# A change to a kernel

A Trainium2 kernel in Tile. Each change is traced through the code before it is run; then its result is given, and at the end why.

## The inputs

From the reference program:

~~~python
kernel_name = 'mk_gnn_preln_d4_gnn_r8_9f9e7b'
~~~

The reference program's inputs, by name, type and shape:

~~~text
x: float32 [512, 512]
src: int32 [16384]
dst: int32 [16384]
L0_gnn_Wq: float32 [512, 512]
L0_gnn_bq: float32 [512]
L0_gnn_Wk: float32 [512, 512]
L0_gnn_bk: float32 [512]
L0_gnn_Wv: float32 [512, 512]
L0_gnn_bv: float32 [512]
L0_gnn_Wo: float32 [512, 512]
L0_gnn_bo: float32 [512]
L0_gnn_W1: float32 [512, 1024]
L0_gnn_b1: float32 [1024]
L0_gnn_W2: float32 [1024, 512]
L0_gnn_b2: float32 [512]
L0_gnn_g1: float32 [512]
L0_gnn_be1: float32 [512]
L0_gnn_g2: float32 [512]
L0_gnn_be2: float32 [512]
L1_gnn_wc: float32 [512, 512]
L1_gnn_wn: float32 [512, 512]
L1_gnn_bias: float32 [512]
L2_gnn_gate_W: float32 [512, 4]
L2_gnn_gate_b: float32 [4]
L2_gnn_Wl: float32 [4, 2, 512, 512]
L2_gnn_bl: float32 [4, 2, 512]
L2_gnn_Wr: float32 [4, 2, 512, 512]
L3_gnn_W: float32 [512, 512]
L3_gnn_b: float32 [512]
~~~

## The kernel

This version passes the check below. Parts that the changes do not touch are left out, as marked.

~~~python
from contextlib import ExitStack
import concourse.bass as bass
import concourse.tile as tile
from concourse import mybir
from concourse.masks import make_identity
from concourse._compat import with_exitstack
F32 = mybir.dt.float32
F16 = mybir.dt.float16
BF16 = mybir.dt.bfloat16
R = mybir.dt.float32r
I32 = mybir.dt.int32
AF = mybir.ActivationFunctionType
ALU = mybir.AluOpType
AX = mybir.AxisListType
PSUM = bass.MemoryType.PSUM
P = 128
N = 512
D = 512
E = 16384
NB = N // P
KB = D // P
H = 8
HD = D // H
FF = 2 * D
FB = FF // P
NX = 4
NCH = E // P
# ... lines 28 to 33 stand in the diff
    x, src, dst, Wq, bq, Wk, bk, Wv, bv, Wo, bo, W1, b1, W2, b2, g1, be1, g2, be2,
    wc, wn, bias1, gate_W, gate_b, Wl, bl, Wr, W3, b3, out,
):
    nc = tc.nc
    const = ctx.enter_context(tc.tile_pool(name="const", bufs=1))
    wpool = ctx.enter_context(tc.tile_pool(name="wpool", bufs=5))
    bcp = ctx.enter_context(tc.tile_pool(name="bcp", bufs=6))
    small = ctx.enter_context(tc.tile_pool(name="small", bufs=4))
    rows = ctx.enter_context(tc.tile_pool(name="rows", bufs=2))
    ps_mm = tc.alloc_tile_pool(name="ps_mm", bufs=2, space=PSUM)
    ps_lo = tc.alloc_tile_pool(name="ps_lo", bufs=2, space=PSUM)
    ps_sc = tc.alloc_tile_pool(name="ps_sc", bufs=1, space=PSUM)
    banks = [(ps_mm, "mm"), (ps_mm, "mm"), (ps_lo, "lo")]
    taken = [0]
    def bank(name):
        pool, tag = banks[taken[0] % len(banks)]
        taken[0] += 1
        return pool.tile([P, 512], F32, tag=tag, name=name)
    nc.scalar.preload_act_table_set("natural_log_exp_and_others")
    sd_i = const.tile([P, 2, NCH], I32, name="sd_i")
    xs = const.tile([P, NB, D], F32, name="xs")
# ... lines 55 to 59 left out
    BQ, BK, B1, BL, G1, BE1 = 0, 4, 8, 16, 32, 36
    def load_vecs():
        at = 0
# ... lines 63 to 72 left out
        t = bcp.tile([P, 512], F32, tag="bc", name=name)
# ... lines 74 to 76 left out
    wq = load_w(Wq, "wq", nc.scalar)
# ... lines 78 to 88 left out
    g1_b, be1_b = load_bc(g1, "g1_b"), load_bc(be1, "be1_b")
    w1 = [load_w(W1[:, i * 512:(i + 1) * 512], f"w1_{i}") for i in range(2)]
    w2 = [load_w(W2[i * 512:(i + 1) * 512, :], f"w2_{i}") for i in range(2)]
    b2_b, g2_b, be2_b = load_bc(b2, "b2_b"), load_bc(g2, "g2_b"), load_bc(be2, "be2_b")
    ones = const.tile([P, 1], F32, name="ones")
    nc.vector.memset(ones, 1.0)
    iota_h = const.tile([P, M], F16, name="iota_h")
    iota8 = const.tile([P, P, 8], F16, name="iota8")
    with tc.tile_pool(name="iotap", bufs=1) as iotap:
        iota8_i = iotap.tile([P, P, 8], I32, name="iota8_i")
        nc.gpsimd.iota(iota8_i, pattern=[[1, P], [0, 8]], base=0, channel_multiplier=0)
        nc.vector.tensor_copy(iota8, iota8_i)
        iota_i = iotap.tile([P, M], I32, name="iota_i")
        nc.gpsimd.iota(iota_i, pattern=[[1, M]], base=0, channel_multiplier=0)
# ... lines 103 to 105 left out
    minus_r = const.tile([P, P], R, name="minus_r")
    nc.vector.tensor_scalar(minus_r, ident, -1.0, None, op0=ALU.mult)
    ones_f = const.tile([P, P], F32, name="ones_f")
    nc.vector.memset(ones_f, 1.0)
    ones_r = const.tile([P, P], R, name="ones_r")
    nc.vector.tensor_copy(ones_r, ones_f)
    tri_i = const.tile([P, NX, NX], I32, name="tri_i")
    nc.gpsimd.iota(tri_i, pattern=[[1, NX], [-1, NX]], base=0, channel_multiplier=0)
    tri = const.tile([P, NX, NX], F32, name="tri")
    nc.vector.tensor_scalar(tri, tri_i, 0.0, None, op0=ALU.is_gt)
    h = const.tile([P, NB, D], F32, name="h")
    hT = const.tile([P, KB, N], F32, name="hT")
# ... lines 118 to 123 left out
    def rsqrt_end(ve, r0, n, name):
# ... lines 125 to 127 left out
        nc.vector.tensor_scalar(t, t, -0.5, 1.5, op0=ALU.mult, op1=ALU.add)
        rs = small.tile([P, n], F32, tag=f"rs{n}", name=f"rs_{name}")
        nc.vector.tensor_mul(rs, t, r0)
        return rs
    def stats_begin(some, name):
        n = len(some)
        mv = small.tile([P, n, 2], F32, tag=f"mv{n}", name=f"mv_{name}")
        for i, row in enumerate(some):
            st = small.tile([P, 6], F32, tag="st", name=f"st_{name}_{i}")
            nc.vector.bn_stats(st, row)
            nc.vector.bn_aggr(mv[:, i, :], st)
        ve = small.tile([P, n], F32, tag=f"ve{n}", name=f"ve_{name}")
        nc.vector.tensor_scalar(ve, mv[:, :, 1], EPS, None, op0=ALU.add)
        return mv, rsqrt_begin(ve, n, name)
    def stats_end(begun):
        return begun[0], rsqrt_end(*begun[1])
    def stats(some, name):
        return stats_end(stats_begin(some, name))
    def norm_relu_begin(blocks, name):
        mv, begun = stats_begin([xs[:, b, :] for b in blocks], f"{name}{blocks[0]}")
        ts = []
        for i, b in enumerate(blocks):
            t = rows.tile([P, D], F32, tag="r0", name=f"nr_{name}{b}")
            nc.vector.tensor_scalar(t, xs[:, b, :], mv[:, i, 0:1], 0.0, op0=ALU.subtract, op1=ALU.max)
            ts.append(t)
        return ts, begun
    def norm_relu_end(blocks, name, begun, first=None):
        rs = rsqrt_end(*begun[1])
        for i, b in enumerate(blocks):
            nc.scalar.activation(h[:, b, :], begun[0][i], AF.Copy, scale=rs[:, i:i + 1])
            if first is not None:
                nc.scalar.activation(first, begun[0][i], AF.Copy, scale=rs[:, i:i + 1])
    def norm_relu(blocks, name, first=None):
        norm_relu_end(blocks, name, norm_relu_begin(blocks, name), first)
    def turn(dst_t, src_t, b, name):
        p = bank(f"tp_{name}{b}")
        for k in range(KB):
            nc.tensor.transpose(p[:, k * P:(k + 1) * P], src_t[:, b, k * P:(k + 1) * P], ident)
        nc.scalar.copy(dst_t[:, :, b * P:(b + 1) * P], p.rearrange("p (k n) -> p k n", k=KB))
    def mm(p, pairs):
        for i, (a, c) in enumerate(pairs):
            nc.tensor.matmul(p, a, c, start=(i == 0), stop=(i == len(pairs) - 1))
    def blk(t, k, j):
        return t[:, k, j * P:(j + 1) * P]
    vecs = const.tile([P, 40], F32, name="vecs")
    ffp = tc.alloc_tile_pool(name="ffp", bufs=1)
    att = tc.alloc_tile_pool(name="att", bufs=1)
# ... lines 175 to 182 stand in the diff
    C = deg_p.tile([P, NB, N], R, name="C")
    ideg_b = deg_p.tile([P, N], F32, name="ideg_b")
    cnt = deg_p.tile([P, NB], F32, name="cnt")
    ct_p = tc.alloc_tile_pool(name="ct_p", bufs=1, side="right")
    CT = ct_p.tile([P, NB, N], R, name="CT")
    W = N // 2
    LEFT, RIGHT = slice(0, W), slice(W, N)
    def first_norm(blocks, begun):
        mv, rs = stats_end(begun)
        nb = small.tile([P, 2], F32, tag="nb", name=f"nb{blocks[0]}")
        nc.vector.scalar_tensor_tensor(nb, mv[:, :, 0], -1.0, rs, op0=ALU.mult, op1=ALU.mult)
        for i, b in enumerate(blocks):
            nc.scalar.activation(h[:, b, :], xs[:, b, :], AF.Relu, bias=nb[:, i:i + 1], scale=rs[:, i:i + 1])
    def project_mm(w, off, j, cols):
        p = bank(f"pqk{off}_{j}_{cols.start}")[:, :W]
        mm(p, [(blk(w, k, j), hT[:, k, cols]) for k in range(KB)])
        return p
    def project_out(p, t, off, j, cols):
        nc.scalar.activation(t[:, j, cols], p, AF.Identity, bias=vecs[:, off + j:off + j + 1])
    def project(w, t, off, j, cols):
        project_out(project_mm(w, off, j, cols), t, off, j, cols)
    AHEAD = 12
    cps = ps_lo.tile([P, M], F32, tag="lo", name="cps")
# ... lines 206 to 208 left out
    def row_act(c):
        if c < NCH and c % 16 in (5, 10, 15):
            dist = ohp.tile([P, M], F16, tag="dist", bufs=2, name=f"dist{c}")
            nc.scalar.activation(dist, iota_h, AF.Abs, bias=nsrc[:, c:c + 1])
            by_act[c] = ohp.tile([P, M], BF16, tag="oha", bufs=5, name=f"oha{c}")
            nc.scalar.activation(by_act[c], dist, AF.Relu, bias=dw_f[:, c:c + 1], scale=ndw[:, c:c + 1])
    def count(c):
        if c % 8 == 0:
            ohd[0] = ohp.tile([P, P, 8], F16, tag="ohd", bufs=3, name=f"ohd{c}")
            nc.vector.tensor_tensor(ohd[0], iota8, dlow_h[:, None, c:c + 8].to_broadcast([P, P, 8]), op=ALU.is_equal)
        if c in by_act:
            ohs = by_act.pop(c)
        else:
            ohs = ohp.tile([P, M], BF16, tag="ohs", name=f"ohs{c}")
            nc.vector.tensor_scalar(ohs, iota_h, src_f[:, c:c + 1], dw_f[:, c:c + 1],
                                    op0=ALU.is_equal, op1=ALU.mult)
        nc.tensor.matmul(cps, ohd[0][:, :, c % 8], ohs, start=(c == 0), stop=(c == NCH - 1))
    def turn_vecs():
        pv = bank("pv")
        nc.tensor.transpose(pv[:, :40], vec_r, ident[:40, :40])
        nc.scalar.copy(vecs, pv[:, :40])
# ... lines 230 to 236 stand in the diff
        for j in range(KB):
            for g in range(2):
                o = g * HD
# ... lines 240 to 255 stand in the diff
        for g in (slice(0, 4), slice(4, 8)):
# ... lines 257 to 285 stand in the diff
        if b == 0:
            aps[hf] = [ps_lo.tile([P, 2, W], F32, tag="lo", name=f"aps{hf}_{k}") for k in range(2)]
        for j in range(KB):
# ... lines 289 to 302 stand in the diff
            nc.tensor.matmul(p, blk(hT, k, b), wv[:, k, :], start=(k == 0), stop=(k == KB - 1))
# ... lines 304 to 313 stand in the diff
        for k in range(2):
            nc.scalar.copy(qT[:, 2 * k:2 * k + 2, hf * W:(hf + 1) * W], aps[hf][k])
    def wo_mm(b, p, ks):
        for k in ks:
            nc.tensor.matmul(p, blk(qT, k, b), wo[:, k, :], start=(k == 0), stop=(k == KB - 1))
    def residual(p, b, name):
        y = rows.tile([P, D], F32, tag="r0", name=f"{name}{b}")
        nc.vector.tensor_add(y, p, h[:, b, :])
        return y
    def count_turn(b):
        p = bank(f"pc{b}")
        for j in range(NB):
            nc.tensor.transpose(p[:, j * P:(j + 1) * P], blk(CT, j, b).bitcast(F32), ident)
        return lambda: nc.scalar.activation(C[:, b, :], p, AF.Copy, accum_out=cnt[:, b:b + 1])
    def norm1(b, y, mv, rs, i=0):
        nc.vector.tensor_scalar(h[:, b, :], y, mv[:, i, 0:1], rs[:, i:i + 1], op0=ALU.subtract, op1=ALU.mult)
    def turn1(hf):
        ps = [bank(f"tp_h1_{hf}_{i}").rearrange("p (k n) -> p k n", k=2) for i in range(2)]
        for i in range(2):
            for k in range(KB):
                nc.tensor.transpose(ps[k // 2][:, k % 2, i * P:(i + 1) * P], h[:, 2 * hf + i, k * P:(k + 1) * P], ident)
        for k in range(KB):
            nc.scalar.activation(hT[:, k, hf * W:(hf + 1) * W], ps[k // 2][:, k % 2, :], AF.Identity,
                                 bias=vecs[:, BE1 + k:BE1 + k + 1], scale=vecs[:, G1 + k:G1 + k + 1])
    def affine1(b):
        nc.vector.tensor_mul(h[:, b, :], h[:, b, :], g1_b)
        nc.vector.tensor_add(h[:, b, :], h[:, b, :], be1_b)
    ffT = {}
    def ff_up_mm(hf, f):
        if f == 0:
            ffT[hf] = ffp.tile([P, FB, W], F32, tag="ffT", name=f"ffT{hf}")
        p = bank(f"pff{hf}_{f}").rearrange("p (i n) -> p i n", i=2)
        for i in range(2):
            mm(p[:, i, :], [(blk(w1[f // 4], k, (f + i) % 4), hT[:, k, hf * W:(hf + 1) * W]) for k in range(KB)])
        return p
    def ff_up_out(hf, f, p):
        for i in range(2):
            nc.scalar.activation(ffT[hf][:, f + i, :], p[:, i, :], AF.Relu,
                                 bias=vecs[:, B1 + f + i:B1 + f + i + 1])
    def ff_up(hf, f):
        ff_up_out(hf, f, ff_up_mm(hf, f))
    def ff_down(b, p, fs):
        c = (b % 2) * P
        for f in fs:
            nc.tensor.matmul(p, ffT[b // 2][:, f, c:c + P], w2[f // 4][:, f % 4, :], start=(f == 0), stop=(f == FB - 1))
    def norm2_a(b, y):
        mv, begun = stats_begin([y], f"l2_{b}")
        t = rows.tile([P, D], F32, tag="r1", name=f"t2_{b}")
        nc.vector.scalar_tensor_tensor(t, y, mv[:, 0, 0:1], g2_b, op0=ALU.subtract, op1=ALU.mult)
        return t, begun
    def norm2_b(b, t, begun):
        rs = rsqrt_end(*begun)
        nc.vector.scalar_tensor_tensor(xs[:, b, :], t, rs, xs[:, b, :], op0=ALU.mult, op1=ALU.add)
        return norm_relu_begin((b,), "n1_")
    def norm2_c(b, begun):
        norm_relu_end((b,), "n1_", begun)
    def add_be2(b):
# ... lines 371 to 377 stand in the diff
                nc.vector.tensor_scalar(di[:, g, :], vi, at, (1 << DIGIT) - 1,
                                        op0=ALU.logical_shift_right, op1=ALU.bitwise_and)
            else:
                nc.vector.tensor_scalar(di[:, g, :], vi, at, None, op0=ALU.logical_shift_right)
                nc.vector.tensor_reduce(top, di[:, g, :], axis=AX.X, op=ALU.max)
# ... lines 383 to 389 stand in the diff
        nc.vector.tensor_reduce(most, sq, axis=AX.X, op=ALU.max)
        nc.vector.tensor_scalar(deg[:, NB + 1:NB + 2], most, 2.0 ** 34, float(4 * E), op0=ALU.is_ge, op1=ALU.mult)
    def check_mm():
        pall = bank("pall")
        nc.tensor.matmul(pall[:1, :NB + 2], ones, deg, start=True, stop=True)
        return pall
    def check_out(pall):
        total = const.tile([1, 1], F32, name="total")
        nc.vector.tensor_reduce(total, pall[:1, :NB + 2], axis=AX.X, op=ALU.add)
        nc.vector.tensor_scalar(flag, total, float(E), None, op0=ALU.not_equal)
    ET = mybir.EngineType
    with tc.manual_schedule(engines={ET.PE, ET.DVE, ET.Activation}):
        pk = {}
        first = [(wk, kT, BK, j, LEFT) if i == 0 else (wq, qT, BQ, j, LEFT) for j in range(KB) for i in range(2)]
        first += [(wk, kT, BK, j, RIGHT) for j in range(2)]
        slow_i = const.tile([P, NCH], I32, name="slow_i")
        nc.vector.tensor_scalar(slow_i, sd_i[:, 0, :], M - 1, None, op0=ALU.bitwise_and)
        src_f = const.tile([P, NCH], F32, name="src_f")
        nc.vector.tensor_copy(src_f, slow_i)
        dlow_i = const.tile([P, NCH], I32, name="dlow_i")
# ... lines 410 to 412 left out
        shi = const.tile([P, NCH], I32, name="shi")
        nc.vector.tensor_scalar(shi, sd_i[:, 0, :], 8, None, op0=ALU.logical_shift_right)
        dw_i = const.tile([P, NCH], I32, name="dw_i")
        nc.vector.tensor_scalar(dw_i, sd_i[:, 1, :], 7, None, op0=ALU.logical_shift_right)
        nc.vector.scalar_tensor_tensor(dw_i, dw_i, 2.0, shi, op0=ALU.mult, op1=ALU.add)
        nc.vector.tensor_scalar(dw_i, dw_i, float(DIGIT), 127.0, op0=ALU.mult, op1=ALU.add)
# ... lines 419 to 421 left out
        nc.vector.tensor_scalar(nsrc, src_f, -1.0, None, op0=ALU.mult)
        ndw = const.tile([P, NCH], F32, name="ndw")
        nc.vector.tensor_scalar(ndw, dw_f, -1.0, None, op0=ALU.mult)
        for c in range(NCH):
# ... lines 426 to 439 left out
            if c in (27, 30):
                turn(hT, h, 2 + (c - 27) // 3, "h0_")
            i, at = divmod(c - 17, 9)
            if 0 <= i < len(first):
                w, t, off, j, cols = first[i]
                if at == 0:
                    pk[i] = project_mm(w, off, j, cols)
                elif at == 5:
                    project_out(pk[i], t, off, j, cols)
            if c == NCH - 8:
                scores(0)
            if c >= 3:
                row_act(c + AHEAD)
            count(c)
        ohp.release()
        soft = tc.alloc_tile_pool(name="soft", bufs=2, reuse_waits="tile")
        vi = soft.tile([P, M], I32, tag="vi", bufs=1, name="vi")
# ... lines 457 to 627 stand in the diff
            begun.append((y, stats_begin([y], f"l1_{2 + i}")))
        for i in range(2):
            y, st = begun[i]
            mv, rs = stats_end(st)
# ... lines 632 to 651 stand in the diff
        ideg = const.tile([P, NB], F32, name="ideg")
        icnt = const.tile([P, NB], F32, name="icnt")
        nanf = const.tile([P, NB], F32, name="nanf")
        nc.vector.tensor_scalar(ideg, deg[:, :NB], 1.0, None, op0=ALU.max)
        nc.vector.reciprocal(ideg, ideg)
        isd1 = const.tile([P, NB], F32, name="isd1")
        nc.vector.tensor_scalar(isd1, deg[:, :NB], 1.0, None, op0=ALU.add)
        rs4 = rsqrt_end(*rsqrt_begin(isd1, NB, "isd"))
        isd = const.tile([P, NB], F32, name="isd")
        nc.vector.tensor_copy(isd, rs4)
        nc.vector.tensor_scalar(icnt, cnt, 1.0, None, op0=ALU.max)
        nc.vector.reciprocal(icnt, icnt)
        nc.vector.reciprocal(nanf, cnt)
        nc.vector.tensor_scalar(nanf, nanf, 0.0, None, op0=ALU.mult)
        ff_up(1, 4)
        ff_up(1, 6)
        banks[:] = [(ps_mm, "mm")]
        turn(hT, h, 0, "h2_")
        turn(hT, h, 1, "h2_")
        banks[:] = [(ps_x, "x")]
        p2, p3 = bank("pf22"), bank("pf23")
        ff_down(2, p2, range(FB))
        y = residual(p2, 2, "y2")
        n1 = norm2_b(2, *norm2_a(2, y))
        norm2_c(2, n1)
        ff_down(3, p3, range(FB))
        y23 = residual(p3, 3, "y2")
    soft.release()
    att.release()
    ps_x.release()
    ps_lo.release()
    ps_mm.release()
    ps = tc.alloc_tile_pool(name="ps", bufs=8, space=PSUM, reuse_waits="tile")
    banks[:] = [(ps, "ps")]
    ffp.release()
    def split_hi(hi, lo, full):
        nc.scalar.copy(hi, full)
# ... lines 689 to 695 left out
    def quarter(t, a, b):
        return t[:, 2 * a:2 * a + 2, W * b:W * (b + 1)]
# ... lines 698 to 723 left out
    def product(p, i, some, fresh=False):
        for m in range(2):
            for l, r in some:
                for k in range(2):
                    nc.tensor.matmul(p[:, m, :], l[i][:, k, m * P:(m + 1) * P], r[i][:, k, :], start=fresh,
                                     stop=(k == 1), skip_group_check=True)
                    fresh = False
    def plus(x, p, y=None):
        t = uu.tile([P, 2, W], F32, tag="u", name="u_sum") if y is None else y
        nc.vector.tensor_add(t, p, x)
        return t
    def seven(name, terms, first, result):
        pa, pb, pc = (halves(f"{name}_{i}") for i in "abc")
# ... lines 737 to 750 left out
    def sums_tile(name):
        return ws.tile([P, 3, 2, W], F32, tag="ws", name=f"ws_{name}")
    def weights0(e):
        l = []
        for nm, src_w in (("wr0", Wr), ("wl0", Wl)):
            w = load_w(src_w[e, 0], f"{nm}_{e}")
            l.append(left_sums(w, sums_tile(f"{nm}_{e}")))
# ... lines 758 to 760 left out
    pair = main.tile([P, 2, NB, D], F32, tag="pair", name="pair")
    beta = pair.bitcast(R)
    hs = main.tile([P, 2, NB, D], R, tag="hs", name="hs")
    def beta_quarter(i, j, value):
        return split_hi(*(beta[:, g, 2 * i:2 * i + 2, j * W:(j + 1) * W] for g in range(2)), value)
    def add_bias1(b):
        nc.vector.tensor_add(xs[:, b, :], xs[:, b, :], bias1_b)
    def alpha_mm(b):
        p = bank(f"pal{b}")
        mm(p, [(blk(hT, k, b), wcs[:, k, :]) for k in range(KB)])
        return lambda: nc.vector.tensor_add(xs[:, b, :], p, xs[:, b, :])
    def gamma_mm(b, p=None, some=range(NB)):
        p = bank(f"psu{b}") if p is None else p
        for j in some:
            for i in range(2):
                nc.tensor.matmul(p, blk(CT, j, b), beta[:, i, j, :], start=(j == 0 and i == 0),
                                 stop=(j == NB - 1 and i == 1))
        return lambda: nc.vector.scalar_tensor_tensor(xs[:, b, :], p, icnt[:, b:b + 1], xs[:, b, :],
                                                      op0=ALU.mult, op1=ALU.add)
# ... lines 780 to 785 left out
    def turn_pe(b):
# ... lines 787 to 789 left out
        return lambda: nc.scalar.copy(hT[:, :, b * P:(b + 1) * P], p.rearrange("p (k n) -> p k n", k=KB))
    def gates_mm(b):
        mm(pg[:, b * NX:(b + 1) * NX], [(blk(hT, k, b), gw[:, k, :]) for k in range(KB)])
    def around_mm(b):
        for k in range(KB):
            for i in range(2):
                nc.tensor.matmul(pag[k], blk(hs[:, i, :, :], b, k), C[:, b, :], start=(b == 0 and i == 0),
                                 stop=(b == NB - 1 and i == 1))
    with tc.manual_schedule(engines={ET.PE, ET.DVE, ET.Activation}):
        RB, rb = right_steps(wns, sums_tile("wns"))
        ub, last = (uu.tile([P, 2, W], F32, tag="u", name=n) for n in ("u_first", "u_last"))
# ... lines 801 to 807 left out
        nc.scalar.copy(ub, ba)
        a3 = norm2_a(3, y23)
        al = [alpha_mm(0)]
        turn(hT, h, 2, "h2_")
        n3 = norm2_b(3, *a3)
        al.append(alpha_mm(1))
        norm2_c(3, n3)
# ... lines 815 to 832 left out
        al.append(alpha_mm(2))
# ... lines 834 to 848 left out
        al.append(alpha_mm(3))
# ... lines 850 to 859 left out
        psu.append(gamma_mm(3, p3, (0, 1)))
# ... lines 861 to 895 left out
        spair = main.tile([P, 2, NB, D], F32, tag="pair", name="sums")
        sums = spair.rearrange("p g s (k n) -> p g s k n", k=2)
        agT = main.tile([P, KB, N], F32, tag="agT", name="agT")
        XR = [right_sums(hT, sums[:, 0, 0:3], sums[:, 0, 3])]
        for k in range(KB):
            nc.vector.tensor_mul(agT[:, k, :], pag[k], ideg_b)
        XR.append(right_sums(agT, sums[:, 1, 0:3], sums[:, 1, 3]))
# ... lines 903 to 905 left out
    def copied(p):
        t = uu.tile([P, 2, W], F32, tag="u", name="u_first")
        nc.scalar.copy(t, p)
# ... lines 909 to 917 left out
    def hidden(e, ws0):
        eT = two.tile([P, KB, N], F32, tag="eT", name=f"eT{e}")
        def result(i, j, value):
            v = value(None)
            for m in range(2):
                o = BL + e * KB + 2 * i + m
                nc.scalar.activation(eT[:, 2 * i + m, j * W:(j + 1) * W], v[:, m, :], AF.Relu, bias=vecs[:, o:o + 1])
        seven(f"pe{e}", [(ws0[0], XR[0]), (ws0[1], XR[1])], copied, result)
        eTs[e] = eT
    def gates():
        lg = main.tile([P, NB, NX], F32, name="lg")
        nc.vector.tensor_add(lg, pg[:, :NB * NX].rearrange("p (b e) -> p b e", e=NX),
                             gb[:, None, :].to_broadcast([P, NB, NX]))
        rank = main.tile([P, NB, NX], F32, name="rank")
        for b in range(NB):
            lj = lg[:, b, None, :].to_broadcast([P, NX, NX])
            li = lg[:, b, :, None].to_broadcast([P, NX, NX])
            ra = small.tile([P, NX, NX], F32, tag="ra", name=f"ra{b}")
            rb = small.tile([P, NX, NX], F32, tag="rb", name=f"rb{b}")
            nc.vector.tensor_tensor(ra, lj, li, op=ALU.is_gt)
            nc.vector.tensor_tensor(rb, lj, li, op=ALU.is_equal)
            nc.vector.tensor_mul(rb, rb, tri)
            nc.vector.tensor_add(ra, ra, rb)
            nc.vector.tensor_reduce(rank[:, b, :], ra, axis=AX.X, op=ALU.add)
# ... lines 942 to 944 left out
        nc.vector.tensor_sub(gt, lg, g4[:, :, None].to_broadcast([P, NB, NX]))
        nc.scalar.activation(gt, gt, AF.Exp)
        z4 = main.tile([P, NB], F32, name="z4")
        nc.vector.tensor_reduce(z4, gt, axis=AX.X, op=ALU.add)
        nc.vector.reciprocal(z4, z4)
        nc.vector.tensor_mul(gt, gt, z4[:, :, None].to_broadcast([P, NB, NX]))
        nc.vector.scalar_tensor_tensor(gt, rank, 2.0, gt, op0=ALU.is_lt, op1=ALU.mult)
        return gt
    def close(e, b, t, zz, gt):
        q = bank(f"pq{e}_{b}")
        mm(q, [(blk(C, a, b), zz[:, i, a, :]) for a in range(NB) for i in range(2)])
        nc.vector.scalar_tensor_tensor(t, q, ideg[:, b:b + 1], t, op0=ALU.mult, op1=ALU.add)
        r = rows.tile([P, D], F32, tag="r1", name=f"re{e}_{b}")
# ... lines 958 to 960 left out
    def outer(e, w, gt):
# ... lines 962 to 964 left out
        zz = main.tile([P, 2, NB, D], R, tag="hs", name=f"zz{e}")
        def result_z(i, j, value):
            v = value(None)
            hi, lo = (zz[:, g, 2 * i:2 * i + 2, j * W:(j + 1) * W] for g in range(2))
            split(hi, lo, v)
        seven(f"pz{e}", [(L, wl)], copied, result_z)
        te = te_p.tile([P, NB, D], F32, tag="te", name=f"te{e}")
        if e < NX - 1:
            bias = [bl_b[:, None, j * W:(j + 1) * W].to_broadcast([P, 2, W]) for j in range(2)]
            def first_o(p):
                ts = []
                for j in range(2):
                    t = uu.tile([P, 2, W], F32, tag="u", name=f"u_b{e}_{j}")
                    nc.vector.tensor_add(t, p, bias[j])
                    ts.append(t)
                return ts
            def result_o(i, j, value):
                t = te[:, 2 * i:2 * i + 2, j * W:(j + 1) * W]
# ... lines 983 to 987 left out
        for b in range(NB):
            if e == NX - 1:
                p = bank(f"po{e}_{b}")
                mm(p, [(blk(eT, k, b), wr[:, k, :]) for k in range(KB)])
# ... lines 992 to 999 left out
    def weighted(b, w3, b3_b, gs):
        p = bank(f"ph{b}")
        mm(p, [(blk(hT, k, b), w3[:, k, :]) for k in range(KB)])
        t = rows.tile([P, D], F32, tag="r0", name=f"th{b}")
        nc.vector.tensor_add(t, p, b3_b)
        gg = rows.tile([P, D], F32, tag="r1", name=f"gg{b}")
# ... lines 1006 to 1008 left out
    def sums_of(p, b, some, gs):
        for c in some:
            for i in range(2):
                nc.tensor.matmul(p, blk(C, c, b), gs[:, i, c, :], start=(c == 0 and i == 0),
                                 stop=(c == NB - 1 and i == 1))
    def out_of(p, b, parts):
        r = rows.tile([P, D], F32, tag="r1", name=f"rm{b}")
        o = uu.tile([P, 2, W], F32, tag="u", name=f"o{b}").rearrange("p m n -> p (m n)")
        n = D // parts
# ... lines 1018 to 1023 left out
    with tc.manual_schedule(engines={ET.PE}):
# ... lines 1025 to 1028 left out
        a2 = weights0(2)
        outer(0, o0, gt)
        o1 = weights1(1)
        hidden(2, a2)
# ... lines 1033 to 1041 left out
        gs = main.tile([P, 2, NB, D], R, tag="hs", name="gs")
        for b in range(NB):
            nc.vector.tensor_add(blk(C, b, b), blk(C, b, b).bitcast(F32), ident)
            nc.vector.tensor_scalar(xs[:, b, :], xs[:, b, :], nanf[:, b:b + 1], None, op0=ALU.add)
# ... lines 1046 to 1066 left out
):
    nc = tc.nc
    const = ctx.enter_context(tc.tile_pool(name="const", bufs=1))
    wpool = ctx.enter_context(tc.tile_pool(name="wpool", bufs=5))
    bcp = ctx.enter_context(tc.tile_pool(name="bcp", bufs=6))
    ohp = ctx.enter_context(tc.tile_pool(name="ohp", bufs=8))
    small = ctx.enter_context(tc.tile_pool(name="small", bufs=4))
    rows = ctx.enter_context(tc.tile_pool(name="rows", bufs=3))
    ps_acc = ctx.enter_context(tc.tile_pool(name="ps_acc", bufs=4, space=PSUM))
    ps = ctx.enter_context(tc.tile_pool(name="ps", bufs=4, space=PSUM))
    def bank(name):
        return ps.tile([P, 512], F32, tag="ps", name=name)
    sd_i = const.tile([P, 2, NCH], I32, name="sd_i")
    nc.sync.dma_start(sd_i[:, 0, :], src.rearrange("(p c) -> p c", p=P))
    nc.sync.dma_start(sd_i[:, 1, :], dst.rearrange("(p c) -> p c", p=P))
    xs = const.tile([P, NB, D], F32, name="xs")
# ... lines 1083 to 1085 left out
    at = 0
# ... lines 1087 to 1091 left out
    BQ, BK, B1, BL = 0, 4, 8, 16
# ... lines 1093 to 1097 left out
        t = bcp.tile([P, 512], F32, tag="bc", name=name)
        nc.sync.dma_start(t, bass.AP(tensor=v.tensor, offset=v.offset, ap=[[0, P], [1, 512]]))
        return t
    wq = load_w(Wq, "wq")
# ... lines 1102 to 1114 left out
    iota_i = const.tile([P, N], I32, name="iota_i")
    nc.gpsimd.iota(iota_i, pattern=[[1, N]], base=0, channel_multiplier=0)
    iota_h = const.tile([P, N], F16, name="iota_h")
    nc.vector.tensor_copy(iota_h, iota_i)
    tri_i = const.tile([P, NX, NX], I32, name="tri_i")
    nc.gpsimd.iota(tri_i, pattern=[[1, NX], [-1, NX]], base=0, channel_multiplier=0)
    tri = const.tile([P, NX, NX], F32, name="tri")
    nc.vector.tensor_scalar(tri, tri_i, 0.0, None, op0=ALU.is_gt)
    sd_f = const.tile([P, 2, NCH], F32, name="sd_f")
    nc.vector.tensor_copy(sd_f, sd_i)
    h = const.tile([P, NB, D], F32, name="h")
    hT = const.tile([P, KB, N], F32, name="hT")
    def stats(row, name):
        st = small.tile([P, 6], F32, tag="st", name=f"st_{name}")
        nc.vector.bn_stats(st, row)
        mv = small.tile([P, 2], F32, tag="mv", name=f"mv_{name}")
        nc.vector.bn_aggr(mv, st)
        ve = small.tile([P, 1], F32, tag="ve", name=f"ve_{name}")
        nc.vector.tensor_scalar(ve, mv[:, 1:2], EPS, None, op0=ALU.add)
        sq = small.tile([P, 1], F32, tag="sq", name=f"sq_{name}")
        nc.scalar.activation(sq, ve, AF.Sqrt)
        rs = small.tile([P, 1], F32, tag="rs", name=f"rs_{name}")
        nc.vector.reciprocal(rs, sq)
        return mv, rs
    def norm_relu(b, name):
        mv, rs = stats(xs[:, b, :], f"{name}{b}")
        t = rows.tile([P, D], F32, tag="r0", name=f"nr_{name}{b}")
        nc.vector.tensor_scalar(t, xs[:, b, :], mv[:, 0:1], 0.0, op0=ALU.subtract, op1=ALU.max)
        nc.scalar.activation(h[:, b, :], t, AF.Copy, scale=rs)
    def turn(dst_t, src_t, b, name):
# ... lines 1145 to 1147 left out
        nc.scalar.copy(dst_t[:, :, b * P:(b + 1) * P], p.rearrange("p (k n) -> p k n", k=KB))
    def mm(p, pairs):
        for i, (a, c) in enumerate(pairs):
            nc.tensor.matmul(p, a, c, start=(i == 0), stop=(i == len(pairs) - 1))
    def blk(t, k, j):
        return t[:, k, j * P:(j + 1) * P]
    vecs = const.tile([P, 32], F32, name="vecs")
    pv = bank("pv")
    nc.tensor.transpose(pv[:, :32], vec_r, ident[:32, :32])
    nc.scalar.copy(vecs, pv[:, :32])
    cps = [ps_acc.tile([P, 512], F32, tag="acc", name=f"cps{j}") for j in range(NB)]
    for c in range(NCH):
        ohs = ohp.tile([P, N], F16, tag="ohs", name=f"ohs{c}")
        nc.vector.tensor_scalar(ohs, iota_h, sd_f[:, 0, c:c + 1], None, op0=ALU.is_equal)
        ohd = ohp.tile([P, N], F16, tag="ohd", name=f"ohd{c}")
        nc.vector.tensor_scalar(ohd, iota_h, sd_f[:, 1, c:c + 1], None, op0=ALU.is_equal)
# ... lines 1164 to 1168 left out
    CT = const.tile([P, NB, N], F32, name="CT")
    mask = const.tile([P, NB, N], F16, name="mask")
    deg = const.tile([P, NB], F32, name="deg")
    for j in range(NB):
        nc.scalar.activation(CT[:, j, :], cps[j], AF.Copy, accum_out=deg[:, j:j + 1])
        nc.vector.tensor_scalar(mask[:, j, :], CT[:, j, :], 0.0, None, op0=ALU.is_gt)
    def layer0():
        with tc.tile_pool(name="att", bufs=1) as att, tc.tile_pool(name="att2", bufs=2) as att2:
            qT = att.tile([P, KB, N], F32, name="qT")
            kT = att.tile([P, KB, N], F32, name="kT")
            v = att.tile([P, NB, D], F32, name="v")
            aoT = att.tile([P, KB, N], F32, name="aoT")
            for w, t, off in ((wq, qT, BQ), (wk, kT, BK)):
                for j in range(KB):
                    p = bank(f"pqk{off}_{j}")
                    mm(p, [(blk(w, k, j), hT[:, k, :]) for k in range(KB)])
                    nc.scalar.activation(t[:, j, :], p, AF.Identity, bias=vecs[:, off + j:off + j + 1])
            for b in range(NB):
                p = bank(f"pv{b}")
                mm(p, [(blk(hT, k, b), wv[:, k, :]) for k in range(KB)])
                nc.vector.tensor_add(v[:, b, :], p, bv_b)
            aps = [ps_acc.tile([P, 512], F32, tag="acc", name=f"aps{j}") for j in range(KB)]
            def av(b, s):
                for hh in range(H):
                    o = (hh % 2) * HD
                    nc.tensor.matmul(aps[hh // 2][o:o + HD, :], v[:, b, hh * HD:(hh + 1) * HD], s[:, hh, :],
                                     start=(b == 0), stop=(b == NB - 1), skip_group_check=True)
            before = None
            for b in range(NB):
                s = att2.tile([P, H, N], F32, name=f"s{b}", tag="s")
                for hh in range(H):
                    o, j = (hh % 2) * HD, hh // 2
                    p = bank(f"psc{b}_{hh}")
                    nc.tensor.matmul(p, kT[o:o + HD, j, b * P:(b + 1) * P], qT[o:o + HD, j, :], start=True, stop=True)
                    nc.vector.scalar_tensor_tensor(s[:, hh, :], p, 1.0 / 8.0, mask[:, b, :],
                                                   op0=ALU.mult, op1=ALU.mult)
                m = att.tile([P, 4, N], F32, name=f"m{b}", tag="tree")
# ... lines 1206 to 1208 left out
                nc.gpsimd.tensor_sub(s, s, m[:, 0:1, :].to_broadcast([P, H, N]))
                nc.scalar.activation(s, s, AF.Exp)
                z = att.tile([P, 4, N], F32, name=f"z{b}", tag="tree")
# ... lines 1212 to 1215 left out
                nc.vector.tensor_mul(s, s, z[:, 1:2, :].to_broadcast([P, H, N]))
# ... lines 1217 to 1220 left out
            for j in range(KB):
                nc.scalar.copy(aoT[:, j, :], aps[j])
            g1_b, be1_b = load_bc(g1, "g1_b"), load_bc(be1, "be1_b")
            for b in range(NB):
                nc.gpsimd.tensor_add(h[:, b, :], h[:, b, :], bo_b)
            for b in range(NB):
                p = bank(f"pwo{b}")
                mm(p, [(blk(aoT, k, b), wo[:, k, :]) for k in range(KB)])
                y = rows.tile([P, D], F32, tag="r0", name=f"y{b}")
                nc.vector.tensor_add(y, p, h[:, b, :])
                mv, rs = stats(y, f"l1_{b}")
                t = rows.tile([P, D], F32, tag="r1", name=f"t{b}")
# ... lines 1233 to 1269 left out
    b2_b, g2_b, be2_b = load_bc(b2, "b2_b"), load_bc(g2, "g2_b"), load_bc(be2, "be2_b")
# ... lines 1271 to 1282 left out
    for b in range(NB):
# ... lines 1284 to 1287 left out
        mv, rs = stats(y, f"l2_{b}")
        t = rows.tile([P, D], F32, tag="r1", name=f"t2{b}")
# ... lines 1290 to 1372 left out
            r = rows.tile([P, D], F32, tag="r1", name=f"re{e}_{b}")
# ... lines 1374 to 1391 left out
        r = rows.tile([P, D], F32, tag="r1", name=f"rm{b}")
# ... lines 1393 to 1409 left out
def kernel(**inputs):
# ... lines 1411 to 1417 left out
    for name in _INS:
        a = _np.ascontiguousarray(inputs[name])
        arrays[f"in_{name}_dram"] = a
        args.append(nc.dram_tensor(f"in_{name}_dram", a.shape, _mybir.dt.from_np(a.dtype), kind="ExternalInput").ap())
    for i, (shape, dtype) in enumerate(_OUTS):
        dt = _mybir.dt.from_np(_np.dtype(dtype))
        args.append(nc.dram_tensor(f"out_{i}_dram", shape, dt, kind="ExternalOutput").ap())
# ... lines 1425 to 1429 left out
~~~

## The check

Each version is built for the chip and then run in the instruction-level simulator with its race detector on. The run must end, and the outputs must be finite and agree with the reference within bounds. A version can fail by a data race, a semaphore race, a deadlock, NaN or inf, wrong values, a read of memory that it has not written, or a refusal by the build. The simulator fills memory that was never written with NaN and refuses most reads of bytes that still belong to an earlier tile. Tile gives a tile its slot at its first write; tiles of one tag take their slots in the order in which the code first writes them, while other ready work may be reordered; a deadlock over slots is found when the kernel is built.

## Change 1, to the kernel above

~~~diff
--- before.py
+++ after.py
@@ -28,6 +28,8 @@
 EPS = 1e-5
 DIGIT = 3
 M = N // 2
+FAR = 2.0 ** 13
+LEAST = 2.0 ** -64
 @with_exitstack
 def fast(
     ctx: ExitStack, tc: tile.TileContext, flag,
@@ -175,8 +177,7 @@
     qT = att.tile([P, KB, N], F32, name="qT")
     kT = att.tile([P, KB, N], F32, name="kT")
     v = att.tile([P, NB, D], F32, name="v")
-    vs = att.tile([P, 2, NB, D], R, name="vs")
-    none8 = att.tile([P, NB, N], R, name="none8")
+    none = att.tile([P, NB, N], F32, name="none")
     deg = const.tile([P, NB + 2], F32, name="deg")
     sq = const.tile([P, 2 * NB], F32, name="sq")
     deg_p = ctx.enter_context(tc.tile_pool(name="deg_p", bufs=1, side="right", reuse_waits="tile"))
@@ -230,7 +231,7 @@
     def place(i):
         hf, b = divmod(i, NB)
         return hf, b, slice(hf * W, (hf + 1) * W)
-    psc, sm, rz, aps = {}, {}, {}, {}
+    psc, sm, far, rz, aps = {}, {}, {}, {}, {}
     def scores(i):
         hf, b, cols = place(i)
         psc[i] = ps_sc.tile([P, H, W], F32, tag="sc", name=f"psc{i}")
@@ -240,16 +241,20 @@
                 nc.tensor.matmul(psc[i][:, 4 * g + j, :], kT[o:o + HD, j, b * P:(b + 1) * P], qT[o:o + HD, j, cols],
                                  start=(j % 2 == 0), stop=True, skip_group_check=True)
     def maximum(i):
+        hf, b, cols = place(i)
         if i == 0:
-            m = rows.tile([P, D], R, tag="r1", name="m0")[:, :W]
+            m = rows.tile([P, D], F32, tag="r1", name="m0")[:, :W]
         else:
-            m = soft.tile([P, W], R, tag="m", bufs=1, name=f"m{i}")
+            m = soft.tile([P, W], F32, tag="m", name=f"m{i}")
         nc.vector.tensor_reduce(m, psc[i].rearrange("p h n -> p n h"), axis=AX.X, op=ALU.max)
         sm[i] = (soft.tile([P, H, W], F32, tag="s", bufs=3, name=f"s{i}"), m)
+    def maximum_far(i):
+        hf, b, cols = place(i)
+        far[i] = soft.tile([P, W], R, tag="mr", name=f"mr{i}")
+        nc.vector.tensor_add(far[i], sm[i][1], none[:, b, cols])
     def minus_max(i):
-        _, m = sm[i]
         for g in range(H // 2):
-            nc.tensor.matmul(psc[i][:, 2 * g:2 * g + 2, :], minus_r, m[:, None, :].to_broadcast([P, 2, W]),
+            nc.tensor.matmul(psc[i][:, 2 * g:2 * g + 2, :], minus_r, far[i][:, None, :].to_broadcast([P, 2, W]),
                              start=False, stop=True, skip_group_check=True)
     def exponent(i):
         s, m = sm[i]
@@ -257,29 +262,26 @@
             nc.scalar.activation(s[:, g, :], psc[i][:, g, :], AF.Exp, scale=1.0 / 8.0)
     def squares(i):
         _, m = sm[i]
-        nc.scalar.activation(m, m.bitcast(F32), AF.Square, accum_out=sq[:, i:i + 1])
+        nc.scalar.activation(m, m, AF.Square, accum_out=sq[:, i:i + 1])
     def total(i):
         s, _ = sm[i]
-        za = soft.tile([P, 4, W], F32, tag="za", bufs=1, name=f"za{i}")
+        za = soft.tile([P, 4, W], F32, tag="za", bufs=2, name=f"za{i}")
         nc.vector.tensor_add(za, s[:, 0:4, :], s[:, 4:8, :])
         nc.vector.tensor_add(za[:, 0:2, :], za[:, 0:2, :], za[:, 2:4, :])
         z = za[:, 2, :]
-        nc.vector.tensor_add(z, za[:, 0, :], za[:, 1, :])
+        nc.vector.scalar_tensor_tensor(z, za[:, 0, :], H * LEAST, za[:, 1, :], op0=ALU.max, op1=ALU.add)
         r = soft.tile([P, 1, W], F32, tag="r", name=f"r{i}")
         nc.scalar.activation(r[:, 0, :], z, AF.Ln)
         nc.scalar.activation(r[:, 0, :], r[:, 0, :], AF.Exp, scale=-1.0)
         rz[i] = (z, r)
     def weight(i):
-        hf, b, cols = place(i)
         z, r = rz[i]
         nc.vector.scalar_tensor_tensor(z, z, -1.0, r[:, 0, :], op0=ALU.mult, op1=ALU.mult)
         nc.vector.scalar_tensor_tensor(r[:, 0, :], z, 2.0, r[:, 0, :], op0=ALU.add, op1=ALU.mult)
-        nc.vector.scalar_tensor_tensor(r[:, 0, :], CT[:, b, cols].bitcast(F32), 0.0, r[:, 0, :],
-                                       op0=ALU.is_gt, op1=ALU.mult)
         rz[i] = r
     def spread(i):
         s, _ = sm[i]
-        nc.vector.tensor_mul(s, s, rz[i].to_broadcast([P, H, W]))
+        nc.vector.scalar_tensor_tensor(s, s, LEAST, rz[i].to_broadcast([P, H, W]), op0=ALU.max, op1=ALU.mult)
     def gather(i):
         hf, b, cols = place(i)
         s, _ = sm[i]
@@ -289,14 +291,8 @@
             for g in range(2):
                 o = g * HD
                 nc.tensor.matmul(aps[hf][j // 2][o:o + HD, j % 2, :], v[:, b, (2 * j + g) * HD:(2 * j + g + 1) * HD],
-                                 s[:, 4 * g + j, :], start=(b == 0 and j % 2 == 0), stop=False,
+                                 s[:, 4 * g + j, :], start=(b == 0 and j % 2 == 0), stop=(b == NB - 1),
                                  skip_group_check=True)
-    def gather_none(i):
-        hf, b, cols = place(i)
-        for k in range(2):
-            for j in range(KB):
-                nc.tensor.matmul(aps[hf][j // 2][:, j % 2, :], blk(vs[:, k, :, :], b, j), none8[:, b, cols],
-                                 start=False, stop=(b == NB - 1 and k == 1), skip_group_check=True)
     def v_mm(b, p=None, ks=range(KB)):
         p = bank(f"pv{b}") if p is None else p
         for k in ks:
@@ -304,10 +300,6 @@
         return p
     def v_add(b, p):
         nc.vector.tensor_add(v[:, b, :], p, bv_b)
-    def v_high(b):
-        nc.scalar.copy(vs[:, 0, b, :], v[:, b, :])
-    def v_low(b):
-        nc.vector.tensor_sub(vs[:, 1, b, :], v[:, b, :], vs[:, 0, b, :].bitcast(F32))
     def add_bo(b):
         nc.vector.tensor_add(h[:, b, :], h[:, b, :], bo_b)
     def heads_out(hf):
@@ -371,7 +363,7 @@
         nc.vector.tensor_add(xs[:, b, :], xs[:, b, :], be2_b)
     top = const.tile([P, 1], F32, name="top")
     def digits(b):
-        di = soft.tile([P, 2, M], I32, tag="di", bufs=2, name=f"di{b}")
+        di = soft.tile([P, 2, M], I32, tag="di", bufs=4, name=f"di{b}")
         for g in range(2):
             at = DIGIT * (2 * b + g)
             if 2 * b + g < 2 * NB - 1:
@@ -383,7 +375,7 @@
                 nc.vector.tensor_scalar(deg[:, NB:NB + 1], top, float(1 << DIGIT), float(4 * E),
                                         op0=ALU.is_ge, op1=ALU.mult)
         di = di.rearrange("p g n -> p (g n)")
-        nc.vector.tensor_scalar(none8[:, b, :], di, 0.0, 1.0 / H, op0=ALU.is_equal, op1=ALU.mult)
+        nc.vector.tensor_scalar(none[:, b, :], di, 0.0, FAR, op0=ALU.is_equal, op1=ALU.mult)
         return lambda: nc.scalar.activation(CT[:, b, :], di, AF.Copy, accum_out=deg[:, b:b + 1])
     def score_check():
         most = const.tile([P, 1], F32, name="most")
@@ -457,171 +449,161 @@
         banks[:] = [(ps_mm, "mm")]
         maximum(0)
         pk = [project_mm(wk, BK, j, RIGHT) for j in (3, 2)]
-        minus_max(0)
-        project_out(pk[0], kT, BK, 3, RIGHT)
         nc.vector.tensor_copy(vi, cps)
         d = [digits(0)]
+        maximum_far(0)
+        minus_max(0)
+        squares(0)
+        project_out(pk[0], kT, BK, 3, RIGHT)
+        d.append(digits(1))
         d[0]()
         exponent(0)
         project_out(pk[1], kT, BK, 2, RIGHT)
-        squares(0)
-        d.append(digits(1))
-        d[1]()
-        d.append(digits(2))
-        d[2]()
+        d += [digits(2), digits(3)]
         pv = [v_mm(0)]
         scores(1)
+        add_bo(1)
+        for b in (1, 2, 3):
+            d[b]()
         total(0)
-        d.append(digits(3))
-        d[3]()
         v_add(0, pv[0])
-        v_high(0)
+        add_bo(0)
         pv.append(v_mm(1))
+        weight(0)
         maximum(1)
+        maximum_far(1)
         minus_max(1)
+        squares(1)
         exponent(1)
-        squares(1)
-        weight(0)
+        spread(0)
         v_add(1, pv[1])
-        spread(0)
+        p = project_mm(wq, BQ, 2, RIGHT)
+        project_out(p, qT, BQ, 2, RIGHT)
+        scores(2)
+        gather(0)
+        total(1)
+        p = project_mm(wq, BQ, 3, RIGHT)
+        maximum(2)
+        maximum_far(2)
+        minus_max(2)
+        squares(2)
+        project_out(p, qT, BQ, 3, RIGHT)
+        exponent(2)
+        weight(1)
+        spread(1)
         p = project_mm(wq, BQ, 0, RIGHT)
         project_out(p, qT, BQ, 0, RIGHT)
-        scores(2)
-        v_low(0)
-        gather(0)
-        total(1)
-        maximum(2)
-        p = project_mm(wq, BQ, 2, RIGHT)
-        minus_max(2)
-        gather_none(0)
-        exponent(2)
-        squares(2)
-        weight(1)
-        spread(1)
-        project_out(p, qT, BQ, 2, RIGHT)
-        v_high(1)
         scores(3)
+        total(2)
+        p = project_mm(wq, BQ, 1, RIGHT)
+        project_out(p, qT, BQ, 1, RIGHT)
         gather(1)
-        total(2)
         maximum(3)
-        p = project_mm(wq, BQ, 3, RIGHT)
-        project_out(p, qT, BQ, 3, RIGHT)
+        maximum_far(3)
         minus_max(3)
+        squares(3)
         exponent(3)
-        squares(3)
-        v_low(1)
         weight(2)
         spread(2)
-        p = project_mm(wq, BQ, 1, RIGHT)
-        project_out(p, qT, BQ, 1, RIGHT)
-        gather_none(1)
         pv.append(v_mm(2))
+        scores(4)
         total(3)
-        add_bo(0)
-        add_bo(1)
-        scores(4)
         v_add(2, pv[2])
-        v_high(2)
+        add_bo(3)
+        gather(2)
         weight(3)
-        gather(2)
+        pv.append(v_mm(3))
         maximum(4)
-        p = v_mm(3, None, (0, 1))
+        maximum_far(4)
         minus_max(4)
+        squares(4)
         exponent(4)
-        squares(4)
-        v_mm(3, p, (2, 3))
-        v_low(2)
         spread(3)
-        ct = [count_turn(0)]
-        v_add(3, p)
-        v_high(3)
+        v_add(3, pv[3])
+        add_bo(2)
+        gather(3)
+        heads_out(0)
         scores(5)
-        gather_none(2)
-        gather(3)
         total(4)
-        v_low(3)
-        ct[0]()
-        ct.append(count_turn(1))
-        gather_none(3)
-        heads_out(0)
-        maximum(5)
-        weight(4)
-        minus_max(5)
-        exponent(5)
-        ct[1]()
-        squares(5)
-        spread(4)
-        add_bo(2)
-        add_bo(3)
         pw = [bank("pwo0"), bank("pwo1")]
         wo_mm(0, pw[0], range(KB))
-        scores(6)
-        wo_mm(1, pw[1], range(KB))
-        total(5)
+        maximum(5)
+        maximum_far(5)
+        minus_max(5)
+        squares(5)
+        exponent(5)
+        weight(4)
         ys = [residual(pw[0], 0, "y")]
         st = [stats_begin(ys[:1], "l1_0")]
-        maximum(6)
-        weight(5)
-        ct.append(count_turn(2))
-        minus_max(6)
-        exponent(6)
+        wo_mm(1, pw[1], range(KB))
+        spread(4)
+        rs = [stats_end(st[0])]
         ys.append(residual(pw[1], 1, "y"))
         st.append(stats_begin(ys[1:], "l1_1"))
-        ct[2]()
+        scores(6)
+        gather(4)
+        maximum(6)
+        maximum_far(6)
+        ct = [count_turn(0), count_turn(1)]
+        minus_max(6)
+        rs.append(stats_end(st[1]))
+        for b in range(2):
+            norm1(b, ys[b], *rs[b])
+        exponent(6)
+        turn1(0)
+        scores(7)
+        total(5)
+        ct[0]()
+        ct[1]()
         squares(6)
-        gather(4)
-        gather_none(4)
-        for b in range(2):
-            norm1(b, ys[b], *stats_end(st[b]))
-        scores(7)
-        turn1(0)
-        spread(5)
         total(6)
         p = ff_up_mm(0, 0)
         maximum(7)
+        maximum_far(7)
+        squares(7)
+        ff_up_out(0, 0, p)
+        p = ff_up_mm(0, 2)
         minus_max(7)
-        ff_up_out(0, 0, p)
+        exponent(7)
+        ff_up_out(0, 2, p)
+        weight(5)
+        spread(5)
         gather(5)
-        gather_none(5)
-        weight(6)
-        exponent(7)
-        squares(7)
-        p = ff_up_mm(0, 2)
-        spread(6)
         ps_sc.release()
         ps_x = tc.alloc_tile_pool(name="ps_x", bufs=4, space=PSUM, reuse_waits="tile")
         banks[:] = [(ps_x, "x")]
+        weight(6)
+        spread(6)
+        p = ff_up_mm(0, 4)
         total(7)
+        ff_up_out(0, 4, p)
         gather(6)
-        ff_up_out(0, 2, p)
-        gather_none(6)
-        p = ff_up_mm(0, 4)
-        ct.append(count_turn(3))
-        ct[3]()
         weight(7)
         spread(7)
+        ff_up(0, 6)
         gather(7)
-        gather_none(7)
-        ff_up_out(0, 4, p)
         heads_out(1)
-        ff_up(0, 6)
+        nc.vector.tensor_add(be1_b, be1_b, b2_b)
         score_check()
+        for b in range(2):
+            affine1(b)
+        for b in range(NB):
+            add_be2(b)
+        p0 = bank("pf20")
+        ff_down(0, p0, range(FB))
+        banks[:] = [(ps_mm, "mm")]
         pall = check_mm()
+        banks[:] = [(ps_x, "x")]
         check_out(pall)
-        nc.vector.tensor_add(be1_b, be1_b, b2_b)
-        p0 = bank("pf20")
-        ff_down(0, p0, range(1))
         pw = [bank("pwo2"), bank("pwo3")]
         wo_mm(2, pw[0], range(KB))
         wo_mm(3, pw[1], range(KB))
-        pdeg = bank("pdeg")
-        mm(pdeg, [(ones_r, C[:, b, :]) for b in range(NB)])
-        ff_down(0, p0, range(1, FB))
-        nc.vector.tensor_scalar(ideg_b, pdeg, 1.0, None, op0=ALU.max)
-        affine1(0)
-        affine1(1)
-        for b in range(NB):
-            add_be2(b)
+        y0 = residual(p0, 0, "y2")
+        a2 = norm2_a(0, y0)
+        n1 = norm2_b(0, *a2)
+        norm2_c(0, n1)
+        p1 = bank("pf21")
+        ff_down(1, p1, range(FB))
         begun = []
         for i in range(2):
             y = residual(pw[i], 2 + i, "y")
@@ -632,20 +614,21 @@
             norm1(2 + i, y, mv, rs)
         banks[:] = [(ps_mm, "mm")]
         turn1(1)
-        y = residual(p0, 0, "y2")
-        a2 = norm2_a(0, y)
+        for b in (2, 3):
+            count_turn(b)()
         banks[:] = [(ps_x, "x")]
-        p1 = bank("pf21")
-        ff_down(1, p1, range(FB))
-        n1 = norm2_b(0, *a2)
-        norm2_c(0, n1)
-        p = ff_up_mm(1, 0)
         y = residual(p1, 1, "y2")
         a2 = norm2_a(1, y)
+        p = ff_up_mm(1, 0)
         ff_up_out(1, 0, p)
         n1 = norm2_b(1, *a2)
         ff_up(1, 2)
         norm2_c(1, n1)
+        banks[:] = [(ps_mm, "mm")]
+        pdeg = bank("pdeg")
+        mm(pdeg, [(ones_r, C[:, b, :]) for b in range(NB)])
+        nc.vector.tensor_scalar(ideg_b, pdeg, 1.0, None, op0=ALU.max)
+        banks[:] = [(ps_x, "x")]
         for b in (2, 3):
             affine1(b)
         nc.vector.reciprocal(ideg_b, ideg_b)
~~~

### Trace

1. Hunks in order.
- Constants `FAR = 2**13` and `LEAST = 2**-64`.
- `att`: `vs` (16 KiB) goes, and `none8` (R) becomes `none` (F32, 8 KiB).
- New dict `far`.
- `maximum` writes `m` in F32 (`soft` tag "m" goes from 1 to 2 bufs). `maximum_far` writes `far[i]` (R, tag "mr", 2 bufs), and `minus_max` reads it.
- `squares` works on F32; `za` has 2 bufs; `z` gets a floor; `weight` loses its CT mask; `spread` clamps at LEAST.
- `gather` now stops its own group; `gather_none`, `v_high` and `v_low` go.
- `di` has 4 bufs, and `digits` writes `none` as 0 or FAR.
- The attention and feed-forward order is rewritten; `count_turn`, `turn1`, `check_mm` and `pdeg` move between "mm" and "x" banks.

2. Space. `att` loses 16 KiB per partition. `soft` grows by 2×2 KiB (di) + 1 KiB (m) + 2 KiB (mr) + 4 KiB (za) = 11 KiB. The total shrinks by 5 KiB while both pools live, so no overflow comes from here.

3. Does the new masking give the same numbers? Where the count is zero, `far = m + 8192`, so the exponent is at most about -8192/8 = -1024 and all eight `s` are 0. Then `z = max(0, 8*2^-64) + 0 = 2^-61`, r is about 2^61, and the `weight` step refines it. `spread` gives 2^-64 * 2^61 = 1/8 per head, which is what `none8` supplied. Where the count is positive, one head is near 1, so z is at least about 1 and the 2^-64 clamp is invisible. Finite and equivalent.

4. Operands. `tensor_add(far[i], sm[i][1], none[:, b, cols])` has SBUF inputs [128,256] F32 and an R output, as `minus_max` needs for its pairing with `minus_r`. `none[:, b]` is written by `digits(b)`. `maximum_far(0)` follows `digits(0)`, and `maximum_far(1)` follows digits 1, 2 and 3. `squares` overwrites `m`, but always after `maximum_far(i)` has read it, for example `maximum_far(7)` and then `squares(7)`; `minus_max(7)` reads the separate `far[7]`.

5. Slots in `soft`.
- `s` has 3 bufs: `exponent(3)` needs `gather(0)`, already issued; `exponent(6)` needs `gather(3)`, issued before `heads_out(0)`; `exponent(7)` needs `gather(4)`, issued before `maximum(6)`.
- `r` has 2 bufs: `total(2)` needs `spread(0)`; `total(6)` needs `spread(4)`; `total(7)` needs `spread(5)`. Each comes earlier.
- `za` has 2 bufs: `total(6)` needs `weight(4)` and `total(7)` needs `weight(5)`, both earlier.
- `di` takes four tiles in four slots, so the late `d[1..3]()` block nothing.

6. PSUM scores and sums. `psc` has one buffer of 8 KiB, four banks. `scores(1)` follows `exponent(0)`, and `scores(7)` follows `exponent(6)`. `aps[0]` fills both "lo" slots until `heads_out(0)`, which precedes `gather(4)`, the first write of `aps[1]`. Reads of qT RIGHT in `scores(4)` come after projections j = 2, 3, 0, 1. `v[:, 2]` and `v[:, 3]` are added before their gathers.

7. "mm" slots. `ps_mm` has `bufs=2`, and `banks[:] = [(ps_mm, "mm")]` holds from the start of this section until `ps_x` is allocated after `ps_sc.release()`. Walk: `pk[0]`, `pk[1]` take both; `project_out` frees each before `v_mm(0)` and `v_mm(1)`. Both are freed by `v_add` before Q2. Q2, Q3, Q0, Q1 are each evacuated. `v_mm(2)` and `v_mm(3)` are freed by `v_add`. `pwo0` and `pwo1` are freed by the two `residual` calls.

8. Next tenants: `ct = [count_turn(0), count_turn(1)]`. PE transposes fill `pc0` and `pc1`, so both slots are taken. Their only readers are the returned lambdas, `nc.scalar.activation(C[:, b, :], p, ...)`. After that come `minus_max(6)`, `stats_end`, `norm1`, `exponent(6)`, and then `turn1(0)`, which calls `bank` twice. Are these in another pool? The list still holds only "mm", since `ps_x` does not exist yet. `tp_h1_0_0` therefore needs the slot of `pc0`, and `tp_h1_0_1` that of `pc1`.

9. When do those slots come free? The calls are `turn1(0)`, `scores(7)`, `total(5)`, `ct[0]()`, `ct[1]()`. The ScalarE order is: the four `hT` activations of `turn1(0)`, Ln and Exp of `total(5)`, then the `pc0` and `pc1` reads. All sit inside `tc.manual_schedule(engines={ET.PE, ET.DVE, ET.Activation})`, so ScalarE keeps the written order; the Trainium skill also states that its queue is strict FIFO. The first `hT` activation waits for the transposes into `tp_h1_0_0`; those wait for `pc0` to be released; that waits for `ct[0]()`, which stands behind the `hT` activations. The cycle is closed.

10. Can anything break it? `ct[0]()` is an explicit `nc.scalar` call, so no other engine can take it, and moving it ahead would break the manual order. The removed version ran `ct[2]()` before `turn1(0)` and never held two turned blocks over it. No other line reads or frees `pc0`.

11. Remaining places, briefly. The "x" pool has four slots; `p0`, `pwo2`, `pwo3`, `p1` fit. `check_mm` and `pdeg` use "mm" with immediate evacuation. `count_turn(b)()` for 2 and 3 runs at once. `affine1(0)` and `affine1(1)` follow `turn1(0)` and the `be1_b` update, and `add_be2` precedes `norm2_b(0)`. No second fault shows.

12. Weighing. The arithmetic and `soft` slots hold. The one fault is certain on the fixed order: two "mm" banks held across `turn1(0)`, which needs both, with their readers later on ScalarE. The build's slot allocation should find a deadlock.

Verdict before the run: it deadlocks (chance of passing: 4 in 100).

### Result

The version deadlocked.

~~~text
DeadlockException: Deadlock detected!
Tile wcs_1710 (needed by I-1711, InstDMACopy from kernel.py::72) is waiting for a slot of tag 'w' of pool 'wpool' (bufs=5); all of that tag's slots are held by w1_0_122, w1_1_124, w2_0_126, w2_1_128, wo_114.
Tile bl_b0_2235 (needed by I-2236, InstDMACopy from kernel.py::76) is waiting for a slot of tag 'bc' of pool 'bcp' (bufs=6); all of that tag's slots are held by b2_b_130, be1_b_120, be2_b_134, bias1_b_1714, g1_b_118, g2_b_132.
Tile tp_h1_0_0_1205 (needed by I-1207, InstMatmult from kernel.py::326) is waiting for a slot of tag 'mm' of pool 'ps_mm' (bufs=2); all of that tag's slots are held by pc0_1181, pc1_1186.
If the tiles on a line above must be live at the same time, raise bufs= for their tag or give some of them another tag.
  line 1408, in kernel: with _tile.TileContext(nc) as tc:
~~~

## Trying a fix

Steps 8 and 9 found this fault: `tp_h1_0_0` wants one of the two `mm` slots of `ps_mm`, held by `pc0` and `pc1`. Moving both ScalarE reads ahead of `turn1(0)` frees both slots for it and keeps both early transposes. The `w` and `bc` waits are likely downstream.

~~~diff
--- before.py
+++ after.py
@@ -551,9 +551,9 @@
             norm1(b, ys[b], *rs[b])
         exponent(6)
+        ct[0]()
+        ct[1]()
         turn1(0)
         scores(7)
         total(5)
-        ct[0]()
-        ct[1]()
         squares(6)
         total(6)
~~~

The transposes into `pc0` and `pc1` need only `CT` and the slots freed by the two residuals, so both copies can finish before `turn1(0)` asks for a bank. No tile or byte is added, and `C` and `cnt` have no earlier reader. The remaining risk is a second fault in the rewritten order or in the far-masking arithmetic that the deadlock hid; a recount of `s`, `za`, `r`, `x` and `r0` slots found none. Chance of passing: 88 in 100.

The patched version passed the check.

The run confirms that the reordered copies clear the slot deadlock; it does not test the masking or any other hunk alone, and the patched version was not run on a chip. The patch cures the fault and gives up only the placement of the two copies behind the `hT` activations and `total(5)`. Writing the transposes of `count_turn(0)` and `count_turn(1)` after `turn1(0)`, still ahead of their copies, is another place to mend.

## Why change 1 failed

The deciding rule comes from the code and the message: a slot is reused only after its last reader, and here that reader is ordered behind an instruction that waits on the next tile. `tc.manual_schedule` keeps that order on the engine. Before the change, `ct[0]()`, `ct[1]()` and `ct[2]()` each stood ahead of `turn1(0)`, and the fourth block was turned later, in an "x" bank.

On a chip. The build stops while the instructions are being ordered, so no program exists and nothing reaches a chip.

The trace in hindsight. Steps 8 to 10 decided it and hold. One detail of step 1 is false and has no bearing on the verdict: `turn1` does not move between banks, since both of its calls take "mm" banks before and after the change. The slot walk of step 7 recounts correctly up to the two `residual` calls, and the 11 KiB of growth against 16 KiB freed in step 2 also holds. The patched version keeps the 8192 shift, the `LEAST` clamp, the `soft` slots and the later bank switches of steps 3 to 6 and 11, and passes with all of them together. Step 11 named no second fault, and none showed in that run.

To carry over. When a reordering under a manual schedule defers the read that evacuates a PSUM tile, count that tag's live tiles at each later first write. Where the new tile finds no free slot, check that the evacuating read which must free one does not wait, on its own engine or through others, for an instruction that needs the new tile.
